# A change to a kernel

A Trainium2 kernel in raw Bass. Each change is traced through the code before it is run; then its result is given, and at the end why.

## The inputs

From the reference program:

~~~python
kernel_name = 'mk_flamingo_gated_d1_seqx_r8_256cd6'
~~~

The reference program's inputs, by name, type and shape:

~~~text
x: float32 [8, 256, 128]
ctx_512: float32 [8, 256, 64]
g_xattn: float32 [1]
g_ffn: float32 [1]
L0_xattn_Wk: float32 [128, 128]
L0_xattn_bk: float32 [128]
L0_xattn_Wq: float32 [128, 128]
L0_xattn_bq: float32 [128]
L0_xattn_Wv: float32 [128, 128]
L0_xattn_bv: float32 [128]
L0_xattn_Wck: float32 [64, 128]
L0_xattn_bck: float32 [128]
L0_xattn_Wcq: float32 [128, 128]
L0_xattn_bcq: float32 [128]
L0_xattn_Wcv: float32 [64, 128]
L0_xattn_bcv: float32 [128]
L0_xattn_Wp: float32 [128, 128]
L0_xattn_bp: float32 [128]
L0_ffn_w1: float32 [8, 512, 128]
L0_ffn_w2: float32 [8, 128, 256]
L0_ffn_router_w: float32 [8, 128]
~~~

## The kernel

This version passes the check below. Parts that the changes do not touch are left out, as marked.

~~~python
from contextlib import ExitStack
import concourse.bass as bass
from concourse import mybir
F32 = mybir.dt.float32
F32R = mybir.dt.float32r
BF16 = mybir.dt.bfloat16
ALU = mybir.AluOpType
ACT = mybir.ActivationFunctionType
AX_X = mybir.AxisListType.X
P = 128
NB, T, C = 8, 256, 128
CC = 64
H, D = 16, 8
QT = T // P
NTILE = NB * QT
STEPS = 8
GH = 4
QUAD = P // GH
# ... lines 19 to 27 stand in the diff
CHUNK = 512
# ... lines 29 to 35 stand in the diff
        def sb(name, shape, dt=F32):
            return attention.enter_context(nc.sbuf_tensor(name, shape, dt))
        def sem(name):
            return es.enter_context(nc.semaphore(name))
        x_all = kept("x_all", [P, NTILE, C])
        tgate = kept("tgate", [P, 2])
# ... lines 42 to 53 stand in the diff
        wv_sb = sb("wv_sb", [P, C])
        wcv_sb = sb("wcv_sb", [CC, C])
        wp_sb = sb("wp_sb", [P, C])
        bvp_sb = sb("bvp_sb", [P, 3, C])
        gate_sb = sb("gate_sb", [P, 2])
# ... lines 59 to 65 stand in the diff
        ctxT = sb("ctxT", [CC, T])
        stats = sb("stats", [P, QT, 6])
        meanvar = sb("meanvar", [P, QT, 2])
        vareps = sb("vareps", [P, QT])
        rstd = sb("rstd", [P, QT])
        part = sb("part", [P, 4, 3, T], BF16)
# ... lines 72 to 75 left out
        mparts = sb("mparts", [P, 2, QT, 3, GH], BF16)
        mrows = sb("mrows", [3 * GH, 2, T], BF16)
        probs = sb("probs", [P, 2 * GH, 2 * T])
        o_sb = sb("o_sb", [P, 2, 2 * T])
        rden = sb("rden", [P, 2, QT, GH])
        ynorm = sb("ynorm", [P, 2, QT, GH, D])
# ... lines 82 to 89 stand in the diff
        bank_o = psum[:, 4, :]
# ... lines 91 to 97 stand in the diff
        ln_step = sem("ln_step")
        rooted = sem("rooted")
        front_filled = sem("front_filled")
# ... lines 101 to 106 stand in the diff
        msplit = sem("msplit")
        m_turned = sem("m_turned")
        m_copied = sem("m_copied")
        m_placed = [sem("m_placed0"), sem("m_placed1")]
        shifted = sem("shifted")
        exped = sem("exped")
        weighed = sem("weighed")
        o_copied = sem("o_copied")
        o_turned = sem("o_turned")
# ... lines 116 to 137 stand in the diff
                    nc.tensor.matmul(a[:, 0:P], identb[:, :], mask_qk[:, :], start=False, stop=True)
                    nc.tensor.matmul(a[:, P:P + T], q[:, P:T], k[:, :], start=True, stop=True)
                    mm = nc.tensor.matmul(a[:, T:T + P], identb[:, :], mask_qk[:, :], start=False, stop=True,
                                          skip_group_check=True)
                else:
                    nc.tensor.matmul(a[:, 0:T], q[:, 0:P], k[:, :], start=True, stop=True)
                    mm = nc.tensor.matmul(a[:, T:2 * T], q[:, P:T], k[:, :], start=True, stop=True)
                mm.then_inc(scored, 1)
                yield
        def pe_shifted(pe, b, par, s):
            attn, h0 = group(s)
            for j in range(GH):
                if j == 0:
                    pe.wait_ge(m_placed[s % 2], 16 * (b * 4 + s // 2 + 1))
                u = (b * STEPS + s) * GH + j
# ... lines 153 to 159 stand in the diff
                    nc.tensor.matmul(s_b[:, 0:P], identb[:, :], mask_kq[:, :], start=False, stop=True,
                                     skip_group_check=True)
                    nc.tensor.matmul(s_b[:, T:T + P], k[:, P:T], q[:, P:T], start=True, stop=False)
                    mm = nc.tensor.matmul(s_b[:, T:T + P], identb[:, :], mask_kq[:, :], start=False, stop=True)
                else:
                    nc.tensor.matmul(s_b[:, 0:T], k[:, 0:P], q[:, :], start=True, stop=True)
                    mm = nc.tensor.matmul(s_b[:, T:2 * T], k[:, P:T], q[:, :], start=True, stop=True)
                mm.then_inc(shifted, 1)
                yield
        def pe_weigh(pe, b, par, s):
            attn, h0 = group(s)
            g = b * STEPS + s
            pe.wait_ge(exped, GH * (g + 1))
# ... lines 173 to 176 left out
            for key_tile in range(2):
                for j in range(GH):
                    first = key_tile == 0
                    skip = P if attn == 0 and not first else 0
                    pr = probs[:, GH * (s % 2) + j, T * key_tile:T * (key_tile + 1) - skip]
                    mm = nc.tensor.matmul(bank_o[QUAD * j:QUAD * (j + 1), T * attn + skip:T * (attn + 1)],
                                          vext[:, par, attn, key_tile, h0 + j, :], pr, start=first,
                                          stop=True, skip_group_check=True)
            mm.then_inc(weighed, 1)
        def pe_turn_max(pe, b, s):
# ... lines 187 to 190 left out
            for t in range(QT):
                mm = nc.tensor.transpose(bank_m[0:3 * GH, P * t:P * (t + 1)],
                                         mparts[:, s % 2, t, :, :].rearrange("p c h -> p (c h)"), identb[:, :])
            mm.then_inc(m_turned, 1)
        def pe_turn_out(pe, b, r):
# ... lines 196 to 201 left out
            for n in range(4):
                mm = nc.tensor.transpose(bank_t[:, P * n:P * (n + 1)], o_sb[:, r % 2, P * n:P * (n + 1)],
                                         ident[:, :])
            mm.then_inc(o_turned, 1)
        def pe_turn_y(pe, b):
            pe.wait_ge(normed, 3 * 4 * (b + 1))
            for t in range(QT):
                mm = nc.tensor.transpose(bank_t[:, P * t:P * (t + 1)], y_sb[:, t, :], ident[:, :])
            mm.then_inc(y_turned, 1)
        def pe_project(pe, b):
            pe.wait_ge(y_copied, b + 1)
            for t in range(QT):
                mm = nc.tensor.matmul(bank_t[:, P * t:P * (t + 1)], yT[:, P * t:P * (t + 1)], wp_sb[:, :],
                                      start=True, stop=True)
            mm.then_inc(projected, 1)
        def pe_front(pe, b, par, item):
            if item == 0:
                if not (isinstance(b, int) and b == 0):
                    pe.wait_ge(front_dve, 10 * b)
                pe.wait_ge(ln_step, 7 * (b + 1))
                for t in range(QT):
                    mm = nc.tensor.transpose(bank_f[:, P * t:P * (t + 1)], xn[:, t, :], ident[:, :])
            elif item in (1, 2, 5):
                if item == 1:
                    pe.wait_ge(front_act, 6 * b + 1)
                elif item == 2:
                    pe.wait_ge(front_dve, 10 * b + 1)
                else:
                    pe.wait_ge(front_dve, 10 * b + 5)
                mm = nc.tensor.matmul(bank_f[:, 0:T], wqk_sb[:, {1: 0, 2: 1, 5: 2}[item], :], xnT[:, :],
                                      start=True, stop=True)
            elif item == 3:
                pe.wait_ge(front_dve, 10 * b + 3)
                if isinstance(b, int):
                    pe.wait_ge(ctx_loaded[par], 16 * (b // 2 + 1))
                else:
                    pe.wait_ge(ctx_loaded[par], 8 * (b - par) + 16)
                pe.nop(nofuse=True)
                for t in range(QT):
                    mm = nc.tensor.transpose(bank_f[0:CC, P * t:P * (t + 1)], ctx_sb[:, par, t, :], ident[:, :])
            elif item == 4:
                pe.wait_ge(front_act, 6 * b + 4)
                mm = nc.tensor.matmul(bank_f[:, 0:T], wck_sb[:, :], ctxT[:, :], start=True, stop=True)
            else:
                pe.wait_ge(front_dve, 10 * b + (7 if item == 6 else 9))
                src, w = (xnT, wv_sb) if item == 6 else (ctxT, wcv_sb)
                for t in range(QT):
                    mm = nc.tensor.matmul(bank_f[:, P * t:P * (t + 1)], src[:, P * t:P * (t + 1)], w[:, :],
                                          start=True, stop=True)
            mm.then_inc(front_filled, 1)
        def later(b, par, s, by):
            return (b, par, s + by) if s + by < STEPS else (b + 1, 1 - par, s + by - STEPS)
        def pe_batch(pe, b, par, first=False, last=False):
            for s in range(STEPS):
                ahead = None if last and s + LEAD >= STEPS else pe_scores(pe, *later(b, par, s, LEAD))
                shift = pe_shifted(pe, b, par, s)
                for j in range(GH):
# ... lines 259 to 262 left out
                    if j == 0:
                        if s == 2 and not first:
                            pe_project(pe, b - 1)
                        if s > 0:
# ... lines 267 to 274 stand in the diff
                            pe_turn_max(pe, tb, ts)
                        if s == 1 and not first:
                            pe_turn_y(pe, b - 1)
                        if s % 2 == 0 and s > 0:
# ... lines 279 to 286 stand in the diff
            for t in range(QT):
                nc.vector.bn_stats(stats[:, t, :], x_all[:, QT * b + t, :]).then_inc(ln_step, 1)
            for t in range(QT):
                dve.wait_ge(ln_step, 7 * b + 1 + t)
                dve.nop(nofuse=True)
# ... lines 292 to 295 left out
            for t in range(QT):
                nc.vector.tensor_scalar(xn[:, t, :], x_all[:, QT * b + t, :], meanvar[:, t, 0:1], rstd[:, t:t + 1],
                                        ALU.subtract, ALU.mult).then_inc(ln_step, 1)
        def dve_max(dve, b, s):
            attn, _ = group(s)
            for j in range(GH):
                g = b * STEPS + s
                dve.wait_ge(scored, GH * g + j + 1)
# ... lines 304 to 314 left out
        def dve_front(dve, b, par, item):
            if item in (1, 2, 4, 5):
                n = {1: Q, 2: K, 4: KC, 5: QC}[item]
                dve.wait_ge(front_act, 6 * b + {1: 2, 2: 3, 4: 5, 5: 6}[item])
                step = 10 * b + {1: 0, 2: 2, 4: 4, 5: 6}[item]
                nc.vector.scalar_tensor_tensor(out=resid[:, n, :], in0=bank_f[:, 0:T], scalar=bqk_sb[:, n:n + 1],
                                               in1=part[:, n, 0, :], op0=ALU.add, op1=ALU.subtract)\
                    .then_inc(front_dve, 1)
                dve.wait_ge(front_dve, step + 1)
                nc.vector.tensor_copy(part[:, n, 1, :], resid[:, n, :]).then_inc(front_dve, 1)
            elif item in (6, 7):
                dve.wait_ge(front_filled, 8 * b + item + 1)
                if not (isinstance(b, int) and b < 2):
                    dve.wait_ge(weighed, STEPS * (b - 1))
                attn = item - 6
                nc.vector.tensor_tensor(
                    vext[:, par, attn, :, :, 0:D],
                    bank_f[:, 0:T].rearrange("p (t h d) -> p t h d", t=QT, d=D),
                    bvp_sb[:, attn, :].rearrange("p (h d) -> p h d", d=D).unsqueeze(1).to_broadcast([P, QT, H, D]),
                    ALU.add).then_inc(front_dve, 1)
        def dve_norm_out(dve, b, r):
# ... lines 336 to 338 left out
            nc.vector.reciprocal(rden[:, :, :, :], t[:, :, :, :, D]).then_inc(normed, 1)
# ... lines 340 to 360 left out
        def dve_batch(dve, b, par, first=False, last=False):
            for s in range(STEPS):
# ... lines 363 to 365 left out
                if not (last and s + LEAD >= STEPS):
                    ab, _, a_s = later(b, par, s, LEAD)
                    ahead = dve_max(dve, ab, a_s)
# ... lines 369 to 376 stand in the diff
                        if s % 2 == 0 and s > 0:
# ... lines 378 to 385 stand in the diff
            g = b * STEPS + s
            for j in range(GH):
                act.wait_ge(shifted, GH * g + j + 1)
                if j == 0 and not (isinstance(g, int) and g < 2):
# ... lines 390 to 393 left out
        def act_front(act, b, item):
            if item > 5:
                return
            act.wait_ge(front_filled, 8 * b + item + 1)
            if item == 0:
                nc.scalar.copy(xnT[:, :], bank_f[:, 0:T]).then_inc(front_act, 1)
            elif item == 3:
                nc.scalar.copy(ctxT[:, :], bank_f[0:CC, 0:T]).then_inc(front_act, 1)
# ... lines 402 to 408 stand in the diff
            g = b * STEPS + s
            act.wait_ge(m_turned, g + 1)
            if not (isinstance(g, int) and g < 2):
                act.wait_ge(m_placed[s % 2], 16 * (b * 4 + s // 2))
            nc.scalar.copy(mrows[:, s % 2, :], bank_m[0:3 * GH, 0:T]).then_inc(m_copied, 1)
        def act_copy_out(act, b, r):
            act.wait_ge(weighed, b * STEPS + 2 * r + 2)
# ... lines 416 to 418 left out
        def act_copy_y(act, b):
            act.wait_ge(y_turned, b + 1)
            nc.scalar.copy(yT[:, :], bank_t[:, 0:T]).then_inc(y_copied, 1)
        def act_batch(act, b, par, first=False, last=False):
            for s in range(STEPS):
                e = act_exp(act, b, s)
                for j in range(GH):
                    next(e)
                    if j == 1:
                        if s % 2 == 0 and s > 0:
# ... lines 429 to 444 stand in the diff
            mp = mparts[:, s % 2]
            pool.wait_ge(maxed, GH * (g + 1))
            pool.nop(nofuse=True)
            nc.gpsimd.tensor_scalar(negmax[:, :, :], rowmax[:, s % 4], -1.0, None, ALU.mult).then_inc(msplit, 1)
# ... lines 449 to 462 left out
        def pool_low(pool, b, n):
            pool.wait_ge(front_dve, 10 * b + 2 * n + 2)
            nc.gpsimd.tensor_tensor(part[:, n, 2, :], resid[:, n, :], part[:, n, 1, :], ALU.subtract)\
                .then_inc(low_done, 1)
        def pool_root(pool, b):
# ... lines 468 to 479 stand in the diff
                if s == 0 and not last:
                    pool_root(pool, b + 1)
                if not last and 2 <= s <= 5:
                    pool_low(pool, b + 1, s - 2)
                if not (last and s + LEAD >= STEPS):
# ... lines 485 to 487 left out
                    pool_weights(pool, b)
        def sp_place_max(sp, b, par, s):
            attn, h0 = group(s)
# ... lines 491 to 513 stand in the diff
                    if not first:
# ... lines 515 to 538 stand in the diff
                run(eng, 2 * i + 1, 1)
                run(eng, 2 * i + 2, 0)
            run(eng, NB - 1, 1, last=True)
        with nc.Block() as block:
            @block.sync
            def _(sp):
# ... lines 545 to 561 stand in the diff
            @block.gpsimd
            def _(pool):
                n = 0
                for m, fill in ((ident, 0.0), (identb, 0.0), (mask_qk, 0.0), (mask_kq, 0.0)):
                    nc.gpsimd.memset(m[:, :], fill).then_inc(const_pool, 1)
                nc.gpsimd.memset(minus_half[:, :], -0.5).then_inc(const_pool, 1)
                pool.wait_ge(const_pool, 5)
                for m in (ident, identb):
                    nc.gpsimd.affine_select(out=m[:, :], in_=m[:, :], compare_op=ALU.not_equal, fill=1.0, base=0,
                                            pattern=[[-1, P]], channel_multiplier=1).then_inc(const_pool, 1)
                nc.gpsimd.affine_select(out=mask_qk[:, :], in_=mask_qk[:, :], compare_op=ALU.is_ge, fill=MASKED,
                                        base=0, pattern=[[-1, P]], channel_multiplier=1).then_inc(const_pool, 1)
                nc.gpsimd.affine_select(out=mask_kq[:, :], in_=mask_kq[:, :], compare_op=ALU.is_ge, fill=MASKED,
                                        base=0, pattern=[[1, P]], channel_multiplier=-1).then_inc(const_pool, 1)
                pool_root(pool, 0)
                for i in range(4):
# ... lines 578 to 588 stand in the diff
                for s in range(TURN):
                    act_copy_max(act, 0, s)
                batches(act, act_batch)
                act_copy_out(act, NB - 1, 3)
                act_copy_y(act, NB - 1)
            @block.vector
            def _(dve):
                nc.vector.memset(qstack[:, :, :, :, :].rearrange("p a b h t -> p (a b h t)").bitcast(mybir.dt.uint32),
                                 0).then_inc(const_dve, 1)
                nc.vector.memset(kstack[ROWS:MROWS, :, :, :, :], 1.0).then_inc(const_dve, 1)
                nc.vector.memset(vext[:, :, :, :, :, D:D + 1], 1.0).then_inc(const_dve, 1)
                nc.vector.memset(vext[:, :, :, :, :, 0:D], 0.0).then_inc(const_dve, 1)
# ... lines 601 to 607 stand in the diff
                    dve_front(dve, 0, 0, item)
                for s in range(LEAD):
                    for _step in dve_max(dve, 0, s):
                        pass
                batches(dve, dve_batch)
                dve_norm_out(dve, NB - 1, 3)
                dve_residual(dve, NB - 1)
            @block.tensor
# ... lines 616 to 622 stand in the diff
                    for _step in pe_scores(pe, 0, 0, s):
                        pass
                    if s > 0:
                        pe_turn_max(pe, 0, s - 1)
                batches(pe, pe_batch)
                pe_weigh(pe, NB - 1, 1, STEPS - 1)
                pe_turn_out(pe, NB - 1, 3)
# ... lines 630 to 638 stand in the diff
    def sem(name):
        return es.enter_context(nc.semaphore(name))
    NTOK = NB * T
    xn2 = sb("xn2", [P, CT, C])
# ... lines 643 to 661 left out
    comb_t = sb("comb_t", [3 * NE, NTOK], BF16)
    pick = sb("pick", [3 * NE, NE, P], BF16)
    silu = sb("silu", [P, IT, CHUNK])
    gated = sb("gated", [P, IT, CHUNK])
    y = sb("y", [P, 2, IT, CHUNK])
    y_hi = sb("y_hi", [P, 2, IT, CHUNK], F32R)
    y_lo = sb("y_lo", [P, 2, IT, CHUNK], F32R)
# ... lines 669 to 678 stand in the diff
    routed, shifted_logits, expo_done, route_step = sem("routed"), sem("shifted_logits"), sem("expo_done"), sem("route_step")
    comb_step, comb_turned, comb_copied = sem("comb_step"), sem("comb_turned"), sem("comb_copied")
    comb_spread, comb_read = sem("comb_spread"), sem("comb_read")
    gate_ready, gate_read = sem("gate_ready"), sem("gate_read")
    up_ready, up_read = sem("up_ready"), sem("up_read")
    y_ready, y_rounded, y_split = sem("y_ready"), sem("y_rounded"), sem("y_split")
    gated_done = sem("gated_done")
    down_done = sem("down_done")
    out_ready, out_copied, out_turned, out_added, stored = (
        sem("out_ready"), sem("out_copied"), sem("out_turned"), sem("out_added"), sem("stored"))
    ROUTE = 12
    NORM = 2 * CT + 1 + CT
    with nc.Block() as block:
        @block.gpsimd
        def _(pool):
            nc.gpsimd.memset(pick[:, :, :], 0.0).then_inc(consts, 1)
# ... lines 695 to 704 left out
            with pool.Fori(0, NCHUNK) as c:
                pool.wait_ge(norm_step, NORM * c + 2 * CT + 1)
                nc.gpsimd.tensor_tensor(rstd2[:, :], vareps2[:, :], minus_half[:, :], ALU.pow).then_inc(rooted2, 1)
# ... lines 708 to 712 left out
            pool.nop().then_inc(y_split, 4)
            with pool.Fori(0, NCHUNK) as c:
                for e in range(NE):
                    for k in range(IT):
# ... lines 717 to 719 left out
                        nc.gpsimd.tensor_tensor(y_lo[:, e % 2, k, :], y[:, e % 2, k, :],
                                                y_hi[:, e % 2, k, :].bitcast(F32), ALU.subtract).then_inc(y_split, 1)
        @block.scalar
        def _(act):
            with act.Fori(0, NCHUNK) as c:
                act.wait_ge(x_turned, c + 1)
                nc.scalar.copy(x_hi[:, bass.ds(c * CHUNK, CHUNK)], bank_turn).then_inc(x_rounded, 1)
                act.wait_ge(shifted_logits, c + 1)
                nc.scalar.activation(expo[:, :, :], logit[:, :, :], ACT.Exp).then_inc(expo_done, 1)
            act.nop().then_inc(gate_read, 2)
            act.nop().then_inc(out_copied, 1)
# ... lines 731 to 751 left out
        def _(dve):
            dve.wait_ge(consts, 6)
            with dve.Fori(0, NCHUNK) as c:
# ... lines 755 to 763 left out
                for t in range(CT):
                    nc.vector.tensor_scalar(xn2[:, t, :], x_all[:, CT * c + t, :], meanvar2[:, t, 0:1],
                                            rstd2[:, t:t + 1], ALU.subtract, ALU.mult).then_inc(norm_step, 1)
# ... lines 767 to 773 left out
                nc.vector.tensor_tensor(logit[:, :, :], r, top[:, :].unsqueeze(2).to_broadcast([P, CT, NE]),
                                        ALU.subtract).then_inc(shifted_logits, 1)
# ... lines 776 to 807 left out
                nc.vector.tensor_copy(combparts[:, :, 1, :], combres[:, :, :]).then_inc(comb_step, 1)
                dve.wait_ge(comb_step, 2 * c + 1)
                nc.vector.tensor_tensor(combparts[:, :, 2, :], combres[:, :, :], combparts[:, :, 1, :],
# ... lines 811 to 819 stand in the diff
                    for k in range(IT):
                        n = (c * NE + e) * IT + k
                        dve.wait_ge(up_ready, n + 1)
                        dve.wait_ge(gate_read, n + 3)
                        nc.vector.tensor_tensor(gated[:, k, :], silu[:, k, :], bank_up[k], ALU.mult)\
                            .then_inc(up_read, 1)
# ... lines 826 to 832 stand in the diff
                dve.wait_ge(out_turned, c + 2)
                for t in range(CT):
                    op = nc.vector.scalar_tensor_tensor(out=x_all[:, CT * c + t, :], in0=bank_turn[:, P * t:P * (t + 1)],
                                                        scalar=tgate[:, 1:2], in1=x_all[:, CT * c + t, :],
                                                        op0=ALU.mult, op1=ALU.add)
                op.then_inc(out_added, 1)
        @block.tensor
        def _(pe):
            with pe.Fori(0, NCHUNK) as c:
                pe.wait_ge(norm_step, NORM * (c + 1))
                for t in range(CT):
                    mm = nc.tensor.transpose(bank_turn[:, P * t:P * (t + 1)], xn2[:, t, :], ident[:, :])
                mm.then_inc(x_turned, 1)
                pe.wait_ge(x_copied, c + 1)
                for t in range(CT):
                    mm = nc.tensor.matmul(bank_route[:, NE * t:NE * (t + 1)], x_t[:, P * t:P * (t + 1)], rw_sb[:, :],
                                          start=True, stop=True)
                mm.then_inc(routed, 1)
# ... lines 851 to 857 stand in the diff
            pe.wait_ge(x_split, NCHUNK)
            pe.nop().then_inc(down_done, 4)
            pe.nop().then_inc(out_turned, 1)
            with pe.Fori(0, NCHUNK) as c:
                tok = bass.ds(c * CHUNK, CHUNK)
                def up(e, k):
                    n = (c * NE + e) * IT + k
                    for bank, col, read, ready in ((bank_gate[k], P * k, gate_read, gate_ready),
                                                   (bank_up[k], INTER + P * k, up_read, up_ready)):
                        pe.wait_ge(read, n + 1)
                        for i, (w, xx) in enumerate(((w_hi, x_hi), (w_hi, x_lo), (w_lo, x_hi))):
                            mm = nc.tensor.matmul(bank, w[:, e, col:col + P], xx[:, tok], start=i == 0, stop=i == 2)
                        mm.then_inc(ready, 1)
                def down(e, k):
                    n = (c * NE + e) * IT + k
# ... lines 873 to 886 stand in the diff
                        if e > 0:
                            down(e - 1, k)
                for k in range(IT):
                    down(NE - 1, k)
                pe.wait_ge(down_done, (c + 1) * NE * IT + 4)
# ... lines 892 to 894 left out
                for t in range(CT):
                    mm = nc.tensor.transpose(bank_turn[:, P * t:P * (t + 1)], out_t[:, P * t:P * (t + 1)], ident[:, :])
                mm.then_inc(out_turned, 1)
        @block.sync
        def _(sp):
            with sp.Fori(0, NCHUNK) as c:
                sp.wait_ge(out_added, c + 2)
                sp.nop(nofuse=True)
                sp.dma_start(out[:, bass.ds(c * CT, CT), :], x_all[:, bass.ds(c * CT, CT), :]).then_inc(stored, 16)
            sp.wait_ge(stored, 16 * NCHUNK)
def kernel(**inputs):
    import numpy as np
    from concourse import bacc
    from concourse.bass_utils import run_bass_kernel_spmd
# ... lines 909 to 915 stand in the diff
        "x": np.ascontiguousarray(a("x").reshape(NTILE, P, C).transpose(1, 0, 2)),
        "ctx_in": np.ascontiguousarray(tiles(a("ctx_512")).transpose(0, 2, 1, 3)),
        "gates": np.concatenate([a("g_xattn"), a("g_ffn")]),
        "wqk": np.ascontiguousarray(np.stack([turned(a(x + n)) for n in ("Wq", "Wk", "Wcq")], 1)),
        "wck": turned(a(x + "Wck")),
# ... lines 921 to 933 stand in the diff
    return r.results[0]["out"].transpose(1, 0, 2).reshape(NB, T, C)
~~~

## The check

Each version is built for the chip and then run in the instruction-level simulator with its race detector on. The run must end, and the outputs must be finite and agree with the reference within bounds. A version can fail by a data race, a semaphore race, a deadlock, NaN or inf, wrong values, a read of memory that it has not written, or a refusal by the build. The simulator fills memory that was never written with NaN and refuses most reads of bytes that still belong to an earlier tile.

## Change 1, to the kernel above

~~~diff
--- before.py
+++ after.py
@@ -19,9 +19,9 @@
 SCALE = float(D) ** -0.5
 MASKED = -1e30
 EPS = 1e-5
-PRODUCTS = [(0, 0), (0, 1), (0, 2), (1, 0), (1, 1), (2, 0)]
-HEAD_ROWS = len(PRODUCTS) * D
-ROWS = 2 * HEAD_ROWS
+NP = 3
+PART_ROWS = NP * D
+ROWS = 96
 MROWS = ROWS + 3
 Q, K, KC, QC = range(4)
 NE, INTER, TOPK = 8, 256, 2
@@ -29,7 +29,8 @@
 NCHUNK = NB * T // CHUNK
 CT = CHUNK // P
 IT = INTER // P
-def gated_attention_experts(nc, x, ctx_in, gates, wqk, wck, bqk, wv, wcv, wp, bvp, w1t, w2t, rwt, out):
+WCOLS = 2 * INTER + IT * C
+def gated_attention_experts(nc, x, ctx_in, gates, wqk, wck, bqk, wv, wcv, wp, bvp, w12t, rwt, scratch, out):
     with ExitStack() as es, ExitStack() as attention:
         def kept(name, shape, dt=F32):
             return es.enter_context(nc.sbuf_tensor(name, shape, dt))
@@ -42,12 +43,11 @@
         ident = kept("ident", [P, P])
         identb = kept("identb", [P, P], BF16)
         minus_half = kept("minus_half", [P, CT])
-        w1_hi = kept("w1_hi", [P, NE, 2 * INTER], F32R)
-        w1_lo = kept("w1_lo", [P, NE, 2 * INTER], F32R)
-        w2_hi = kept("w2_hi", [P, NE, IT, C], F32R)
-        w2_lo = kept("w2_lo", [P, NE, IT, C], F32R)
+        w_hi = kept("w_hi", [P, NE, WCOLS], F32R)
+        w_lo = kept("w_lo", [P, NE, WCOLS], F32R)
         rw_sb = kept("rw_sb", [P, NE])
         ctx_sb = sb("ctx_sb", [P, 2, QT, CC])
+        w_stage = sb("w_stage", [P, WCOLS])
         wqk_sb = sb("wqk_sb", [P, 3, C])
         wck_sb = sb("wck_sb", [CC, C])
         bqk_sb = sb("bqk_sb", [P, 4])
@@ -59,7 +59,7 @@
         mask_qk = sb("mask_qk", [P, P], BF16)
         mask_kq = sb("mask_kq", [P, P], BF16)
         qstack = sb("qstack", [MROWS, 2, 2, H, T], BF16)
-        kstack = sb("kstack", [MROWS, 2, 2, H // 2, T], BF16)
+        kstack = sb("kstack", [MROWS, 2, 2, H, T], BF16)
         vext = sb("vext", [P, 2, 2, QT, H, QUAD])
         xn = sb("xn", [P, QT, C])
         xnT = sb("xnT", [P, T])
@@ -82,8 +82,6 @@
         y_sb = sb("y_sb", [P, QT, C])
         yT = sb("yT", [P, T])
         proj_b = sb("proj_b", [P, QT, C])
-        w1_sb = sb("w1_sb", [P, NE, 2 * INTER])
-        w2_sb = sb("w2_sb", [P, NE, IT, C])
         psum = es.enter_context(nc.psum_tensor("psum", [P, 8, 512], F32))
         bank_a = [psum[:, 0, :], psum[:, 1, :]]
         bank_b = [psum[:, 2, :], psum[:, 3, :]]
@@ -91,7 +89,7 @@
         bank_t = psum[:, 5, :]
         bank_f = psum[:, 6, :]
         bank_m = psum[:, 7, :].bitcast(BF16)
-        w_in, x_in, moe_in = sem("w_in"), sem("x_in"), sem("moe_in")
+        w_in, x_in = sem("w_in"), sem("x_in")
         ctx_loaded = [sem("ctx_loaded0"), sem("ctx_loaded1")]
         const_pool, const_dve = sem("const_pool"), sem("const_dve")
         gate_done = sem("gate_done")
@@ -101,6 +99,7 @@
         front_act = sem("front_act")
         front_dve = sem("front_dve")
         low_done = sem("low_done")
+        parts_out = [sem(f"parts_out{n}") for n in range(4)]
         stacked = [sem(f"stacked{n}") for n in range(4)]
         scored = sem("scored")
         maxed = sem("maxed")
@@ -116,22 +115,24 @@
         normed = sem("normed")
         y_turned, y_copied, projected = sem("y_turned"), sem("y_copied"), sem("projected")
         x1_step = sem("x1_step")
+        w_staged = sem("w_staged")
         w_hi_done, w_lo_done = sem("w_hi_done"), sem("w_lo_done")
         def group(s):
             return s % 2, GH * (s // 2)
         LEAD, TURN = 3, 2
+        FRONT_SLOTS = [(0, 3), (1, 1), (1, 3), (2, 1), (2, 3), (3, 1), (3, 3), (4, 1)]
         def pe_scores(pe, b, par, s):
             attn, h0 = group(s)
             for j in range(GH):
                 if s == attn and j == 0:
-                    pe.wait_ge(stacked[QC if attn else Q], 16 * 2 * len(PRODUCTS) * (b + 1))
-                    pe.wait_ge(stacked[KC if attn else K], 16 * 2 * len(PRODUCTS) * (b + 1))
+                    pe.wait_ge(stacked[QC if attn else Q], 16 * NP * (b + 1))
+                    pe.wait_ge(stacked[KC if attn else K], 16 * (b + 1))
                 yield
                 u = (b * STEPS + s) * GH + j
                 if not (isinstance(u, int) and u < 2):
                     pe.wait_ge(maxed, u - 1)
                 q = qstack[0:ROWS, par, attn, h0 + j, :]
-                k = kstack[0:ROWS, par, attn, (h0 + j) % (H // 2), :]
+                k = kstack[0:ROWS, par, attn, h0 + j, :]
                 a = bank_a[j % 2]
                 if attn == 0:
                     nc.tensor.matmul(a[:, 0:P], q[:, 0:P], k[:, 0:P], start=True, stop=False)
@@ -153,7 +154,7 @@
                 if not (isinstance(u, int) and u < 2):
                     pe.wait_ge(exped, u - 1)
                 q = qstack[0:MROWS, par, attn, h0 + j, :]
-                k = kstack[0:MROWS, par, attn, (h0 + j) % (H // 2), :]
+                k = kstack[0:MROWS, par, attn, h0 + j, :]
                 s_b = bank_b[j % 2]
                 if attn == 0:
                     nc.tensor.matmul(s_b[:, 0:T], k[:, 0:P], q[:, :], start=True, stop=True)
@@ -267,8 +268,8 @@
                             pe_weigh(pe, b, par, s - 1)
                         elif not first:
                             pe_weigh(pe, b - 1, 1 - par, STEPS - 1)
-                    if j == 1 and not last and 1 <= s <= 4:
-                        pe_front(pe, b + 1, 1 - par, 2 * s - 2)
+                    if not last and (s, j) in FRONT_SLOTS:
+                        pe_front(pe, b + 1, 1 - par, FRONT_SLOTS.index((s, j)))
                     if j == 2:
                         if not (last and s + TURN >= STEPS):
                             tb, _, ts = later(b, par, s, TURN)
@@ -279,8 +280,6 @@
                             pe_turn_out(pe, b, s // 2 - 1)
                         elif s == 0 and not first:
                             pe_turn_out(pe, b - 1, 3)
-                    if j == 3 and not last and 1 <= s <= 4:
-                        pe_front(pe, b + 1, 1 - par, 2 * s - 1)
         def dve_norm_x(dve, b):
             if not (isinstance(b, int) and b == 0):
                 dve.wait_ge(front_filled, 8 * (b - 1) + 1)
@@ -369,8 +368,8 @@
                 for j in range(GH):
                     if ahead:
                         next(ahead)
-                    if j == 1 and not last and 1 <= s <= 4:
-                        dve_front(dve, b + 1, 1 - par, 2 * s - 2)
+                    if not last and (s, j) in FRONT_SLOTS:
+                        dve_front(dve, b + 1, 1 - par, FRONT_SLOTS.index((s, j)))
                     if j == 0 and s == 2 and not first:
                         dve_residual(dve, b - 1)
                     if j == 2:
@@ -378,8 +377,6 @@
                             dve_norm_out(dve, b, s // 2 - 1)
                         elif s == 0 and not first:
                             dve_norm_out(dve, b - 1, 3)
-                    if j == 3 and not last and 1 <= s <= 4:
-                        dve_front(dve, b + 1, 1 - par, 2 * s - 1)
         def act_exp(act, b, s):
             attn, _ = group(s)
             width = P + T if attn == 0 else 2 * T
@@ -402,7 +399,7 @@
             else:
                 n = {1: Q, 2: K, 4: KC, 5: QC}[item]
                 if not (isinstance(b, int) and b == 0):
-                    act.wait_ge(stacked[n], 16 * 2 * len(PRODUCTS) * b)
+                    act.wait_ge(parts_out[n], 16 * b)
                 nc.scalar.activation(part[:, n, 0, :], bank_f[:, 0:T], ACT.Identity, bias=bqk_sb[:, n:n + 1])\
                     .then_inc(front_act, 1)
         def act_copy_max(act, b, s):
@@ -429,16 +426,14 @@
                             act_copy_out(act, b, s // 2 - 1)
                         elif s == 0 and not first:
                             act_copy_out(act, b - 1, 3)
-                        if not last and 1 <= s <= 4:
-                            act_front(act, b + 1, 2 * s - 2)
                     if j == 2:
                         if not (last and s + TURN >= STEPS):
                             tb, _, ts = later(b, par, s, TURN)
                             act_copy_max(act, tb, ts)
                         if s == 1 and not first:
                             act_copy_y(act, b - 1)
-                    if j == 3 and not last and 1 <= s <= 4:
-                        act_front(act, b + 1, 2 * s - 1)
+                    if not last and (s, j) in FRONT_SLOTS:
+                        act_front(act, b + 1, FRONT_SLOTS.index((s, j)))
         def pool_split_max(pool, b, s):
             g = b * STEPS + s
             n = 5 * g
@@ -468,12 +463,11 @@
             pool.wait_ge(ln_step, 7 * b + 5)
             nc.gpsimd.tensor_tensor(rstd[:, :], vareps[:, :], minus_half[:, 0:QT], ALU.pow).then_inc(rooted, 1)
         def pool_weights(pool, e):
-            nc.gpsimd.tensor_copy(w1_hi[:, e, :], w1_sb[:, e, :]).then_inc(w_hi_done, 1)
-            nc.gpsimd.tensor_copy(w2_hi[:, e], w2_sb[:, e]).then_inc(w_hi_done, 1)
-            pool.wait_ge(w_hi_done, 2 * e + 2)
-            nc.gpsimd.tensor_tensor(w1_lo[:, e, :], w1_sb[:, e, :], w1_hi[:, e, :].bitcast(F32), ALU.subtract)\
-                .then_inc(w_lo_done, 1)
-            nc.gpsimd.tensor_tensor(w2_lo[:, e], w2_sb[:, e], w2_hi[:, e].bitcast(F32), ALU.subtract)\
+            pool.wait_ge(w_staged, 16 * (e + 1))
+            pool.nop(nofuse=True)
+            nc.gpsimd.tensor_copy(w_hi[:, e, :], w_stage[:, :]).then_inc(w_hi_done, 1)
+            pool.wait_ge(w_hi_done, e + 1)
+            nc.gpsimd.tensor_tensor(w_lo[:, e, :], w_stage[:, :], w_hi[:, e, :].bitcast(F32), ALU.subtract)\
                 .then_inc(w_lo_done, 1)
         def pool_batch(pool, b, par, first=False, last=False):
             for s in range(STEPS):
@@ -491,23 +485,24 @@
             sp.wait_ge(m_copied, b * STEPS + s + 1)
             sp.dma_start(qstack[ROWS:MROWS, par, attn, h0:h0 + GH, :], mrows[:, s % 2, :])\
                 .then_inc(m_placed[s % 2], 16)
-        def sp_stack(sp, b, par, n, which):
+        def sp_parts_out(sp, b, n):
+            sp.wait_ge(low_done, 4 * b + n + 1)
+            if not (isinstance(b, int) and b == 0):
+                sp.nop(nofuse=True)
+                sp.wait_ge(stacked[n], 16 * (NP if n in (Q, QC) else 1) * b)
+            sp.dma_start(scratch[n].rearrange("a p t -> p a t"), part[:, n, :, :]).then_inc(parts_out[n], 16)
+        def sp_stack(sp, b, par, n):
             attn = n // 2
-            stack = qstack if n in (Q, QC) else kstack
-            side = 0 if n in (Q, QC) else 1
-            sp.wait_ge(front_act, 6 * b + {Q: 2, K: 3, KC: 5, QC: 6}[n])
-            if which:
-                sp.nop(nofuse=True)
-                sp.wait_ge(low_done, 4 * b + n + 1)
-            for c, parts in enumerate(PRODUCTS):
-                p = parts[side]
-                if (p > 0) != which:
-                    continue
-                for e in range(2):
-                    rows = slice(HEAD_ROWS * e + D * c, HEAD_ROWS * e + D * (c + 1))
-                    cols = slice(H // 2 * e, H // 2 * (e + 1)) if side == 0 else slice(0, H // 2)
-                    sp.dma_start(stack[rows, par, attn, cols, :], part[64 * e:64 * (e + 1), n, p, :])\
-                        .then_inc(stacked[n], 16)
+            sp.wait_ge(parts_out[n], 16 * (b + 1))
+            parts = scratch[n].rearrange("a (d h) t -> a d (h t)", d=D)
+            if n in (K, KC):
+                sp.dma_start(kstack[0:NP * PART_ROWS, par, attn, :, :].rearrange("p h t -> p (h t)"),
+                             parts.unsqueeze(0).to_broadcast([NP, NP, D, H * T])).then_inc(stacked[n], 16)
+            else:
+                for a in range(NP):
+                    rows = slice(PART_ROWS * a, PART_ROWS * (a + 1))
+                    sp.dma_start(qstack[rows, par, attn, :, :].rearrange("p h t -> p (h t)"),
+                                 parts[a].unsqueeze(0).to_broadcast([NP, D, H * T])).then_inc(stacked[n], 16)
         def sp_batch(sp, b, par, first=False, last=False):
             for s in range(STEPS):
                 if s == 0 and not last:
@@ -515,24 +510,30 @@
                         sp.wait_ge(front_filled, 8 * (b - 1) + 4)
                     sp.nop(nofuse=True)
                     sp.dma_start(ctx_sb[:, 1 - par, :, :], ctx_in[b + 1]).then_inc(ctx_loaded[1 - par], 16)
+                if s == 1 and not last:
+                    sp.wait_ge(shifted, b * STEPS * GH + 1)
+                    sp.nop(nofuse=True)
+                if s == 2 and not last:
+                    sp_parts_out(sp, b + 1, Q)
+                if s == 3 and not last:
+                    sp_stack(sp, b + 1, 1 - par, Q)
+                if s == 5 and not last:
+                    sp_stack(sp, b + 1, 1 - par, QC)
+                if s == 5:
+                    if not first:
+                        sp.wait_ge(w_lo_done, b)
+                        sp.nop(nofuse=True)
+                    sp.dma_start(w_stage[:, :], w12t[:, b, :]).then_inc(w_staged, 16)
                 if not (last and s + TURN >= STEPS):
                     sp_place_max(sp, *later(b, par, s, TURN))
-                if last:
-                    continue
-                if s == 1:
-                    sp.wait_ge(shifted, b * STEPS * GH + 1)
-                    sp.nop(nofuse=True)
-                    sp_stack(sp, b + 1, 1 - par, Q, False)
-                elif s == 2:
-                    sp_stack(sp, b + 1, 1 - par, K, False)
-                    sp_stack(sp, b + 1, 1 - par, Q, True)
-                elif s == 3:
-                    sp_stack(sp, b + 1, 1 - par, K, True)
-                    sp_stack(sp, b + 1, 1 - par, KC, False)
-                    sp_stack(sp, b + 1, 1 - par, QC, False)
-                elif s == 4:
-                    sp_stack(sp, b + 1, 1 - par, KC, True)
-                    sp_stack(sp, b + 1, 1 - par, QC, True)
+                if s == 2 and not last:
+                    sp_parts_out(sp, b + 1, K)
+                if s == 3 and not last:
+                    sp_stack(sp, b + 1, 1 - par, K)
+                    sp_parts_out(sp, b + 1, KC)
+                if s == 4 and not last:
+                    sp_stack(sp, b + 1, 1 - par, KC)
+                    sp_parts_out(sp, b + 1, QC)
         def batches(eng, run):
             run(eng, 0, 0, first=True)
             with eng.Fori(0, NB // 2 - 1) as i:
@@ -545,17 +546,16 @@
                 for dst, src in ((x_all[:, 0:QT, :], x[:, 0:QT, :]), (x_all[:, QT:, :], x[:, QT:, :])):
                     sp.dma_start(dst, src).then_inc(x_in, 16)
                 for dst, src in ((wqk_sb[:, :, :], wqk), (bqk_sb[:, :], bqk), (wck_sb[:, :], wck),
-                                 (wv_sb[:, :], wv), (wcv_sb[:, :], wcv), (wp_sb[:, :], wp),
+                                 (wv_sb[:, :], wv), (wcv_sb[:, :], wcv), (wp_sb[:, :], wp), (rw_sb[:, :], rwt),
                                  (bvp_sb[:, :, :], bvp.unsqueeze(0).to_broadcast([P, 3, C])),
                                  (gate_sb[:, :], gates.unsqueeze(0).to_broadcast([P, 2]))):
                     sp.dma_start(dst, src).then_inc(w_in, 16)
                 sp.dma_start(ctx_sb[:, 0, :, :], ctx_in[0]).then_inc(ctx_loaded[0], 16)
-                for dst, src in ((w1_sb[:, :, :], w1t), (w2_sb[:, :, :, :], w2t), (rw_sb[:, :], rwt)):
-                    sp.dma_start(dst, src).then_inc(moe_in, 16)
                 sp.wait_ge(const_dve, 1)
-                for which in (False, True):
-                    for n in range(4):
-                        sp_stack(sp, 0, 0, n, which)
+                for n in range(4):
+                    sp_parts_out(sp, 0, n)
+                for n in range(4):
+                    sp_stack(sp, 0, 0, n)
                 for s in range(TURN):
                     sp_place_max(sp, 0, 0, s)
                 batches(sp, sp_batch)
@@ -578,11 +578,10 @@
                     pool_low(pool, 0, i)
                 for s in range(LEAD):
                     pool_split_max(pool, 0, s)
-                pool.wait_ge(moe_in, 48)
                 batches(pool, pool_batch)
             @block.scalar
             def _(act):
-                act.wait_ge(w_in, 16 * 8)
+                act.wait_ge(w_in, 16 * 9)
                 nc.scalar.activation(tgate[:, :], gate_sb[:, :], ACT.Tanh).then_inc(gate_done, 1)
                 for item in range(8):
                     act_front(act, 0, item)
@@ -601,7 +600,7 @@
                 nc.vector.memset(vext[:, :, :, :, :, D + 1:], 0.0).then_inc(const_dve, 1)
                 dve.wait_ge(const_dve, 5)
                 dve.wait_ge(x_in, 32)
-                dve.wait_ge(w_in, 16 * 8)
+                dve.wait_ge(w_in, 16 * 9)
                 dve.wait_ge(gate_done, 1)
                 dve_norm_x(dve, 0)
                 for item in range(8):
@@ -616,7 +615,7 @@
             def _(pe):
                 pe.wait_ge(const_pool, 9)
                 pe.wait_ge(const_dve, 5)
-                pe.wait_ge(w_in, 16 * 8)
+                pe.wait_ge(w_in, 16 * 9)
                 for item in range(8):
                     pe_front(pe, 0, 0, item)
                 for s in range(LEAD):
@@ -630,9 +629,9 @@
                 pe_turn_y(pe, NB - 1)
                 pe_project(pe, NB - 1)
         attention.close()
-        experts(nc, es, x_all, tgate, ident, identb, w1_hi, w1_lo, w2_hi, w2_lo, rw_sb,
+        experts(nc, es, x_all, tgate, ident, identb, w_hi, w_lo, rw_sb,
                 minus_half, psum, out)
-def experts(nc, es, x_all, tgate, ident, identb, w_hi, w_lo, w2_hi, w2_lo, rw_sb, minus_half,
+def experts(nc, es, x_all, tgate, ident, identb, w_hi, w_lo, rw_sb, minus_half,
             psum, out):
     def sb(name, shape, dt=F32):
         return es.enter_context(nc.sbuf_tensor(name, shape, dt))
@@ -669,10 +668,10 @@
     out_t = sb("out_t", [P, CHUNK])
     bank_gate = [psum[:, k, :] for k in range(IT)]
     bank_up = [psum[:, IT + k, :] for k in range(IT)]
-    bank_comb = psum[:, 4, :]
+    bank_comb = [psum[:, 4, :], psum[:, 7, :]]
     bank_out = psum[:, 5, :]
     bank_turn = psum[:, 6, :]
-    bank_route = psum[:, 7, :]
+    bank_route = psum[:, 5, :]
     consts = sem("consts")
     norm_step, rooted2 = sem("norm_step"), sem("rooted2")
     x_turned, x_rounded, x_copied, x_split = sem("x_turned"), sem("x_rounded"), sem("x_copied"), sem("x_split")
@@ -811,9 +810,9 @@
                                         ALU.subtract).then_inc(comb_step, 1)
                 dve.wait_ge(comb_turned, c + 1)
                 nc.vector.tensor_copy(comb_t[:, bass.ds(c * CHUNK, CHUNK)],
-                                      bank_comb.bitcast(BF16)[0:3 * NE, 0:CHUNK]).then_inc(comb_copied, 1)
+                                      bank_comb[0].bitcast(BF16)[0:3 * NE, 0:CHUNK]).then_inc(comb_copied, 1)
             dve.nop().then_inc(up_read, 2)
-            dve.nop().then_inc(comb_read, 1)
+            dve.nop().then_inc(comb_read, 2)
             dve.nop().then_inc(out_added, 1)
             with dve.Fori(0, NCHUNK) as c:
                 for e in range(NE):
@@ -826,7 +825,7 @@
                         dve.wait_ge(up_read, n + 3)
                         dve.wait_ge(comb_spread, c * NE + e + 1)
                         dve.wait_ge(y_split, n + 1)
-                        op = nc.vector.tensor_tensor(y[:, e % 2, k, :], gated[:, k, :], bank_comb, ALU.mult)
+                        op = nc.vector.tensor_tensor(y[:, e % 2, k, :], gated[:, k, :], bank_comb[e % 2], ALU.mult)
                         op.then_inc(y_ready, 1)
                     dve.wait_ge(y_ready, (c * NE + e + 1) * IT)
                     dve.sem_inc(comb_read, 1)
@@ -851,7 +850,7 @@
                 pe.wait_ge(comb_step, 2 * c + 2)
                 pe.nop(nofuse=True)
                 for t in range(CT):
-                    mm = nc.tensor.transpose(bank_comb.bitcast(BF16)[0:3 * NE, P * t:P * (t + 1)],
+                    mm = nc.tensor.transpose(bank_comb[0].bitcast(BF16)[0:3 * NE, P * t:P * (t + 1)],
                                              combparts[:, t, :, :].rearrange("p c e -> p (c e)"), identb[:, :])
                 mm.then_inc(comb_turned, 1)
             pe.wait_ge(comb_copied, NCHUNK)
@@ -873,14 +872,15 @@
                     pe.wait_ge(y_split, n + 5)
                     if e == 0 and k == 0:
                         pe.wait_ge(out_copied, c + 1)
-                    for i, (w, yy) in enumerate(((w2_hi, y_hi), (w2_hi, y_lo), (w2_lo, y_hi))):
-                        mm = nc.tensor.matmul(bank_out, w[:, e, k, :], yy[:, e % 2, k, :],
+                    col = 2 * INTER + C * k
+                    for i, (w, yy) in enumerate(((w_hi, y_hi), (w_hi, y_lo), (w_lo, y_hi))):
+                        mm = nc.tensor.matmul(bank_out, w[:, e, col:col + C], yy[:, e % 2, k, :],
                                               start=e + k + i == 0, stop=e == NE - 1 and k == IT - 1 and i == 2)
                     mm.then_inc(down_done, 1)
                 for e in range(NE):
                     pe.wait_ge(comb_read, c * NE + e + 1)
                     pe.nop(nofuse=True)
-                    nc.tensor.matmul(bank_comb, pick[:, e, :], comb_t[:, tok], start=True, stop=True)\
+                    nc.tensor.matmul(bank_comb[e % 2], pick[:, e, :], comb_t[:, tok], start=True, stop=True)\
                         .then_inc(comb_spread, 1)
                     for k in range(IT):
                         up(e, k)
@@ -909,7 +909,7 @@
     def a(name):
         return np.asarray(inputs[name])
     def turned(w):
-        return np.ascontiguousarray(w.reshape(*w.shape[:-1], 2, H // 2, D).swapaxes(-1, -2).reshape(w.shape))
+        return np.ascontiguousarray(w.reshape(*w.shape[:-1], H, D).swapaxes(-1, -2).reshape(w.shape))
     x = "L0_xattn_"
     tiles = lambda t: t.reshape(NB, QT, P, t.shape[-1])
     arrays = {
@@ -921,13 +921,15 @@
         "bqk": np.ascontiguousarray(np.stack([turned(a(x + n)) for n in ("bq", "bk", "bck", "bcq")], 1)),
         "wv": a(x + "Wv"), "wcv": a(x + "Wcv"), "wp": a(x + "Wp"),
         "bvp": np.stack([a(x + n) for n in ("bv", "bcv", "bp")]),
-        "w1t": np.ascontiguousarray(a("L0_ffn_w1").transpose(2, 0, 1)),
-        "w2t": np.ascontiguousarray(a("L0_ffn_w2").reshape(NE, C, IT, P).transpose(3, 0, 2, 1)),
+        "w12t": np.concatenate([
+            a("L0_ffn_w1").transpose(2, 0, 1),
+            a("L0_ffn_w2").reshape(NE, C, IT, P).transpose(3, 0, 2, 1).reshape(P, NE, IT * C)], 2),
         "rwt": np.ascontiguousarray(a("L0_ffn_router_w").T),
     }
     nc = bacc.Bacc("TRN2", target_bir_lowering=False, num_devices=1)
     args = {n: nc.dram_tensor(n, v.shape, mybir.dt.from_np(v.dtype), kind="ExternalInput").ap()
             for n, v in arrays.items()}
+    args["scratch"] = [nc.dram_tensor(f"parts{n}", (NP, P, T), BF16, kind="Internal").ap() for n in range(4)]
     args["out"] = nc.dram_tensor("out", (P, NTILE, C), F32, kind="ExternalOutput").ap()
     gated_attention_experts(nc, **args)
     r = run_bass_kernel_spmd(nc, [arrays], core_ids=[0])
~~~

### Trace

1. Hunks in order.
- PRODUCTS and HEAD_ROWS go. NP=3, PART_ROWS=24, ROWS=96 as a literal, MROWS=99.
- Parameters: w12t and scratch replace w1t and w2t. w_hi and w_lo are [P, NE, 768]. w_stage is new.
- kstack gets H heads instead of H//2. w1_sb and w2_sb go.
- Semaphores: moe_in goes; parts_out[4] and w_staged come.
- FRONT_SLOTS moves the front items on PE, DVE and ACT.
- pe_scores: new stacked thresholds, and the k index is h0+j. pe_shifted likewise.
- act_front waits on parts_out. pool_weights reads w_stage.
- sp_parts_out is new, sp_stack is rewritten, and sp_batch is reordered.
- Startup: w_in counts 9, and four parts_out then four stacks are issued.
- experts: bank_comb becomes banks 4 and 7, bank_route becomes bank 5, and comb_read is seeded with 2. Down weights come from columns of w_hi and w_lo.
- Host: turned() with H, w12t, and the scratch DRAM tensors.

2. Space. kstack goes from 2·2·8·256·2 = 16 KiB to 32 KiB per partition. w_stage adds 3 KiB, while w1_sb (16 KiB) and w2_sb (8 KiB) leave. The hi/lo totals are unchanged. The net is 5 KiB less, so no shortage arises.

3. Layout of the scratch trip. turned() now gives channel d·16+h. `part[:, n, :, :]` goes to scratch as [part, channel, t]. `"a (d h) t -> a d (h t)"` then has 16·256 contiguous elements for each d. On the K side, the broadcast adds a leading repeat, so row 24a+8c+d holds part c. On the Q side, row 24a+8c+d holds part a. All nine products are formed, which is a superset of the earlier six. The destination has partitions only in dim 0, as the Trainium skill's SBUF page requires. The source is DRAM, so its repeats are legal.

4. Do the written rows cover the read rows? The K write is `kstack[0:NP * PART_ROWS, par, attn, :, :]`, that is rows 0 to 71. The Q writes are rows 0-23, 24-47 and 48-71. The reads are `qstack[0:ROWS, ...]` and `kstack[0:ROWS, ...]`, rows 0 to 95, and in pe_shifted `0:MROWS`, rows 0 to 98. So rows 72 to 95 need another writer.

5. For qstack: `nc.vector.memset(qstack[:, :, :, :, :]....bitcast(uint32), 0)` covers all 99 rows, and SP waits `const_dve >= 1` before stacking. Rows 72-95 of qstack are zero.

6. For kstack: the only memset is `nc.vector.memset(kstack[ROWS:MROWS, :, :, :, :], 1.0)`, rows 96 to 98. Could another memset be hidden? The increments of const_dve are qstack, the kstack ones rows, vext D, vext 0:D and vext D+1:, five in all. They stand in consecutive printed lines, and `dve.wait_ge(const_dve, 5)` matches. The GpSimd memsets cover ident, identb, the two masks and minus_half. sp_place_max writes qstack only. Before the change, two heads' halves of 48 rows each filled all 96 rows. Now rows 72-95 of kstack have no writer, in any par, attn or head.

7. Does a zero in qstack hide this? The first use is pe_scores(0, 0, s=0), j=0: `matmul(a[:, 0:P], q[:, 0:P], k[:, 0:P])` with 96 contraction rows. The moving operand includes k rows 72-95, which hold the simulator's fill, NaN. Zero times NaN is NaN, so every score would be NaN even if the read itself were allowed. The read is unconditional and occurs in the prologue, before any batch.

8. Does anything fail earlier? Startup on SP: sp_parts_out(0, n) waits `low_done >= n+1`, which pool_low(0, i) supplies after front_dve 2n+2. act_front at b=0 skips its parts_out wait. sp_stack then waits parts_out 16. PE waits stacked[Q] >= 48, and three DMAs give 48. It waits stacked[K] >= 16, and one DMA gives 16. KC and QC match too. No deadlock precedes the first score, and DRAM is read only after its own completion count. w_in has nine DMAs, counting rw_sb, and the three waits are 16·9.

9. Steady state. For b=1, sp_parts_out waits `stacked[n] >= 16·NP` or 16 before overwriting scratch, and stacked covers the reads of the scratch. act_front waits parts_out 16·b, so part slot 0 is free. DVE's part slot 1 follows front_act, hence that wait. GpSimd's slot 2 follows front_dve. The kstack reuse follows `shifted >= b·32+1`, which means that every shifted matmul of batch b−1 is complete, since matmuls finish in order.

10. SP progress. At s=2 SP places group 4, then waits for K's low part, issued by Pool at s=3 before its split there. At s=4 it places group 6, then waits for QC's low part at Pool's s=5. PE at s=5 needs only groups up to 5 placed, so this does not circle. Scores of b+1 start at s=5 with Q and K stacks issued at s=3, and QC is issued at the start of s=5 for use at s=6.

11. Weights. w_stage for b is loaded at s=5 after `w_lo_done >= b`. Pool waits 16·(e+1), then w_hi_done e+1. Each expert now has one increment on each count, which agrees. Column 512+128k selects the w2 part of w12t, whose flattened order is (k, c), as stored.

12. experts. Spread e waits comb_read >= c·8+e+1. With a seed of 2 this means that experts up to e−2 are read, which frees bank 4 or 7. bank_route and bank_out both use bank 5, but in separate loops. The route reads end before comb_copied, on which PE waits with NCHUNK. No fault shows here.

13. Weighing. The deciding fault is the read of kstack rows 72-95 by the first score matmul, certain on every schedule. It is met before any other change matters. The simulator may word it as NaN on the way, but its root is a read of bytes that were never written. The forecast is a failure by an uninitialised read, with NaN as the alternative label.

Verdict before the run: it reads memory that it has not written, or goes out of bounds (chance of passing: 3 in 100).

### Result

The version read memory that it had not written, or went out of bounds.

~~~text
RuntimeError: Attempt to read data for sbuf tensor kstack (id: 27) accessed memory that's partially uninitialized
~~~

## Trying a fix

Step 6 found it: `kstack` rows 72 to 95 have no writer, which is the message's "partially uninitialized" on `kstack`. A repair that keeps these rows in the matmuls must supply finite padding there. Shortening `pe_scores` alone would leave `pe_shifted` reading 0 to 98; one zero fill before stacking serves both.

~~~diff
--- before.py
+++ after.py
@@ -552,5 +552,5 @@
                     sp.dma_start(dst, src).then_inc(w_in, 16)
                 sp.dma_start(ctx_sb[:, 0, :, :], ctx_in[0]).then_inc(ctx_loaded[0], 16)
-                sp.wait_ge(const_dve, 1)
+                sp.wait_ge(const_dve, 2)
                 for n in range(4):
                     sp_parts_out(sp, 0, n)
@@ -595,9 +595,10 @@
                 nc.vector.memset(qstack[:, :, :, :, :].rearrange("p a b h t -> p (a b h t)").bitcast(mybir.dt.uint32),
                                  0).then_inc(const_dve, 1)
+                nc.vector.memset(kstack[64:ROWS, :, :, :, :], 0.0).then_inc(const_dve, 1)
                 nc.vector.memset(kstack[ROWS:MROWS, :, :, :, :], 1.0).then_inc(const_dve, 1)
                 nc.vector.memset(vext[:, :, :, :, :, D:D + 1], 1.0).then_inc(const_dve, 1)
                 nc.vector.memset(vext[:, :, :, :, :, 0:D], 0.0).then_inc(const_dve, 1)
                 nc.vector.memset(vext[:, :, :, :, :, D + 1:], 0.0).then_inc(const_dve, 1)
-                dve.wait_ge(const_dve, 5)
+                dve.wait_ge(const_dve, 6)
                 dve.wait_ge(x_in, 32)
                 dve.wait_ge(w_in, 16 * 9)
@@ -615,5 +616,5 @@
             def _(pe):
                 pe.wait_ge(const_pool, 9)
-                pe.wait_ge(const_dve, 5)
+                pe.wait_ge(const_dve, 6)
                 pe.wait_ge(w_in, 16 * 9)
                 for item in range(8):
~~~

The fill covers rows 64 to 95, starting on a quadrant boundary. SP waits for two increments before its DMAs overwrite rows 64 to 71, and later batches leave the padding alone. Both full-count waits become 6. No space is added. The remaining risk is a second fault behind the first score, in the reordered batches or the shared expert banks; the trace and the counts show none, so a pass is likely. Chance of passing: 88 in 100.

The patched version passed the check.

The patched version passed, so the fill completes what the first score matmul reads, and no second fault showed in the simulator; it was not run on a chip. The patch cures the fault and keeps the 72-row layout, at the price of one more memset. SP's raised wait was not tested alone: `low_done` already follows DVE's wait for 6, so it states an order that the startup chain also gives.

## Why change 1 failed

The deciding rule is the check's: no read of unwritten memory. Before the change, `HEAD_ROWS * e` with `HEAD_ROWS` 48 put two halves into `kstack`, which filled rows 0 to 95 of it.

On a chip (not run) the `qstack` rows opposite the padding are zero, so finite leftovers would cancel and a leftover NaN or Inf pattern would not. What SBUF holds at the start is not settled here, so harm is possible but not certain.

The trace in hindsight. Steps 4 to 6 decided it and hold. The first run settles the choice in step 13 between NaN and a refused read: the read itself was refused. Step 12's claim about the route reads rests partly on left-out lines. The first run stopped too early to test it; the patched version passed with those lines unchanged. The same pass agrees with steps 8 to 11: apart from the raised startup counts of `const_dve`, the patch leaves the waits and orders they trace as they were.

To carry over. When a packed layout shrinks but the matmul's row constant is kept as padding, list the writers of every contracted row in both operands; a memset that zeroes one stack does nothing for the other.
